# A change to a kernel

A Trainium2 kernel in raw Bass. Each change is traced through the code before it is run; then its result is given, and at the end why.

## The inputs

From the reference program:

~~~python
kernel_name = 'mk_xattn_ffn_d4_seqx_r8_94c0ba'
~~~

The reference program's inputs, by name, type and shape:

~~~text
x: float32 [32, 64, 128]
ctx_1024: float32 [32, 64, 128]
L0_xattn_ln1_g: float32 [128]
L0_xattn_ln1_b: float32 [128]
L0_xattn_ln2_g: float32 [128]
L0_xattn_ln2_b: float32 [128]
L0_xattn_Wq: float32 [128, 1024]
L0_xattn_Wkv: float32 [128, 2048]
L0_xattn_Wo: float32 [1024, 128]
L0_ffn_ln_gamma: float32 [128]
L0_ffn_ln_beta: float32 [128]
L0_ffn_fc1_q: int32 [128, 512]
L0_ffn_fc1_scales: float32 [1, 512]
L0_ffn_fc1_bias: float32 [512]
L0_ffn_fc2_q: int32 [512, 128]
L0_ffn_fc2_scales: float32 [4, 128]
L0_ffn_fc2_bias: float32 [128]
L1_xattn_Wq: float32 [128, 128]
L1_xattn_bq: float32 [128]
L1_xattn_Wk: float32 [128, 128]
L1_xattn_bk: float32 [128]
L1_xattn_Wv: float32 [128, 128]
L1_xattn_bv: float32 [128]
L1_xattn_Wo: float32 [128, 128]
L1_xattn_bo: float32 [128]
L1_ffn_w_r1: float32 [128, 32]
L1_ffn_b_r1: float32 [32]
L1_ffn_w_r2: float32 [32, 8]
L1_ffn_b_r2: float32 [8]
L1_ffn_w_h1: float32 [128, 32]
L1_ffn_b_h1: float32 [32]
L1_ffn_w_h2: float32 [32, 1]
L1_ffn_b_h2: float32 [1]
L1_ffn_expert_w1: float32 [8, 256, 64]
L1_ffn_expert_b1: float32 [8, 64]
L1_ffn_expert_w2: float32 [8, 64, 384]
L1_ffn_expert_b2: float32 [8, 384]
L1_ffn_w_s1: float32 [256, 64]
L1_ffn_b_s1: float32 [64]
L1_ffn_w_s2: float32 [64, 384]
L1_ffn_b_s2: float32 [384]
L1_ffn_shared_weight: float32 []
L1_ffn_w_f1: float32 [128, 256]
L1_ffn_b_f1: float32 [256]
L1_ffn_w_f2: float32 [256, 128]
L1_ffn_b_f2: float32 [128]
L1_ffn_integration_weight: float32 [128]
L1_ffn_mu: float32 [128]
L2_xattn_Wq: float32 [128, 128]
L2_xattn_bq: float32 [128]
L2_xattn_Wk: float32 [128, 128]
L2_xattn_bk: float32 [128]
L2_xattn_Wv: float32 [128, 128]
L2_xattn_bv: float32 [128]
L2_xattn_Wo: float32 [128, 128]
L2_xattn_bo: float32 [128]
L2_ffn_W_in: float32 [128, 512]
L2_ffn_b_in: float32 [512]
L2_ffn_W_out: float32 [512, 128]
L2_ffn_b_out: float32 [128]
L3_xattn_Wq: float32 [128, 128]
L3_xattn_bq: float32 [128]
L3_xattn_Wk: float32 [128, 128]
L3_xattn_bk: float32 [128]
L3_xattn_Wv: float32 [128, 128]
L3_xattn_bv: float32 [128]
L3_xattn_Wo: float32 [128, 128]
L3_xattn_bo: float32 [128]
L3_ffn_gate_w: float32 [8, 128]
L3_ffn_weight: float32 [8, 128, 128]
~~~

## The kernel

This version passes the check below. Parts that the changes do not touch are left out, as marked.

~~~python
from contextlib import ExitStack
import numpy as np
import concourse.bass as bass
from concourse import mybir
F32 = mybir.dt.float32
BF16 = mybir.dt.bfloat16
I32 = mybir.dt.int32
U32 = mybir.dt.uint32
ALU = mybir.AluOpType
ACT = mybir.ActivationFunctionType
AX = mybir.AxisListType
B, S, D = 32, 64, 128
# ... lines 13 to 17 left out
H0, DH0 = 16, 64
# ... lines 19 to 21 left out
F0 = 512
FC = F0 // P
E, HE = 8, 64
EC = E * HE // P
# ... lines 26 to 67 left out
    def before(self, job, t, more=0):
# ... lines 69 to 93 left out
ROWS, NROWS = pack([("f0_b2", D), ("a1_bo", D), ("a2_bo", D), ("a3_bo", D), ("f2_bo", D),
                    ("f0_s1", F0), ("f0_s2", FC * D), ("b_r2", E)])
W0, NW0 = pack([("q", 1024), ("k", 1024), ("v", 1024), ("o", 1024)])
WA, NWA = pack([(f"{a}{w}", D) for a in ("a1", "a2", "a3") for w in "qkvo"])
W1F, NW1F = pack([("e1x", 512), ("e1v", 512), ("e2", EC * 384), ("s1x", HE), ("s1v", HE), ("s2", 384),
                  ("r1", 32), ("r2", E), ("h1", 32), ("h2", P), ("f1", 256), ("f2", 256)])
W2F, NW2F = pack([("in", F0), ("out", F0)])
W3F, NW3F = pack([("gate", E), ("w", E * D)])
CONST, NCONST = pack([("ident", P), ("two", HE), ("head", H2), ("half", 2), ("iota", E), ("m1", P),
                      ("m2", S), ("m3", S), ("sel", EC * P), ("selw", 2 * P)])
def build(nc, A, out, stop=99):
    banks = Banks()
    ctx = ExitStack()
    with ctx:
# ... lines 108 to 126 left out
        w0q = sb("w0q", [P, 2, F0], I32)
# ... lines 128 to 145 left out
        sclA = sb("sclA", [P, H0, D])
        prjB = sb("prjB", [P, H0, D])
        f0w1 = sb("f0w1", [P, F0])
# ... lines 149 to 201 left out
        def sp_load_be2(sp):
            sp.wait_ge(zeroed, 1)
            for q in range(3):
                sp.dma_start(be2[32 * q:32 * q + E, :], A["b_e2"]).then_inc(loaded_be2, 16)
# ... lines 206 to 344 left out
        class Tail:
# ... lines 346 to 400 left out
            def turn(self, pe, t):
                norm, base = (normB, self.base2) if self.double else (normA, self.base)
                k = self.plan.bank("lnt", t)
                fill(pe, self.plan, "lnt", t)
                pe.wait_ge(norm.y_ready, t.times(1, base + 1))
                nc.tensor.transpose(ps(k, P), yln[:, t.n % 2, norm.i, :], ident).then_inc(full[k], 1)
# ... lines 407 to 432 left out
        q0T = carve(2 * H0 * P).rearrange("p (u b h q) -> p u b h q", u=2, b=2, h=H0)
# ... lines 434 to 436 left out
        u0T = carve(2 * H0 * P).rearrange("p (u h q) -> p u h q", u=2, h=H0)
# ... lines 438 to 443 left out
        def a0_pe(pe, step):
# ... lines 445 to 460 left out
            if t.valid(TILES):
# ... lines 462 to 465 left out
                for h in range(H0):
                    m = nc.tensor.matmul(ps(a0.bank("out", t), D), u0T[:, u, h, :], prjB[:, h, :], start=h == 0, stop=h == H0 - 1)
# ... lines 468 to 491 left out
            if t.valid(TILES):
                tail_a0.turn(pe, t)
# ... lines 494 to 555 left out
        def a0_dve(dve, step):
            t = step - 3
            if t.valid(TILES):
                for b in range(2):
                    filled(dve, a0, f"s{b}a", t)
                    filled(dve, a0, f"s{b}b", t)
                    nc.vector.tensor_reduce(negmax0[:, b, :], psum[:, 2 * b:2 * b + 2, :].rearrange("p a (g k) -> p (a g) k", g=4),
                                            AX.X, ALU.max, negate=True).then_inc(a0_max, 1)
# ... lines 564 to 647 left out
        def f0_pe(pe, step):
# ... lines 649 to 669 left out
            if t.valid(TILES):
                tail_f0.turn(pe, t)
# ... lines 672 to 708 left out
        def a1_pe(pe, step):
# ... lines 710 to 743 left out
            t = step - 4
            if t.valid(TILES):
                tail_a1.turn(pe, t)
            t = step - 1
            if t.valid(TILES):
                u, k = t.n % 2, a1.bank("pt", t)
                fill(pe, a1, "pt", t)
                pe.wait_ge(a1_probs, t.times(1, 1))
                nc.tensor.transpose(ps(k, P), p1[:, u, :], ident).then_inc(full[k], 1)
        def a1_act(act, step):
            t = step - 1
            if t.valid(TILES):
                u, k = t.n % 2, a1.bank("s", t)
                act.wait_ge(a1_max, t.times(1, 1))
                nc.scalar.activation(e1[:, u, :], ps(k, P), ACT.Exp, bias=sm1[:, u, 0:1], accum_out=sm1[:, u, 1:2]) \
                    .then_inc(free[k], 1)
            t = step
            if t.valid(TILES):
                u, k = t.n % 2, a1.bank("qk", t)
                if t.n == 0:
                    act.wait_ge(bqs_ready, 3)
                filled(act, a1, "qk", t)
                nc.scalar.activation(qk1[:, u, 0, :], ps(k, P), ACT.Identity, bias=bqs[:, 0:1], scale=D ** -0.5)
                nc.scalar.activation(qk1[:, u, 1, :], ps(k, P, P), ACT.Identity, bias=vec("a1_bk")).then_inc(free[k], 1)
            t = step - 4
            if t.valid(TILES):
                tail_a1.store(act, t)
            t = step - 1
            if t.valid(TILES):
                u, k = t.n % 2, a1.bank("pt", t)
                filled(act, a1, "pt", t)
                nc.scalar.activation(pT1[:, u, :], ps(k, P), ACT.Copy).then_inc(free[k], 1)
        def a1_dve(dve, step):
            t = step - 1
            if t.valid(TILES):
                u, k = t.n % 2, a1.bank("s", t)
                filled(dve, a1, "s", t)
                nc.vector.tensor_reduce(sm1[:, u, 0:1], ps(k, P), AX.X, ALU.max, negate=True).then_inc(a1_max, 1)
            t = step - 2
            if t.valid(TILES):
                u, k = t.n % 2, a1.bank("att", t)
                filled(dve, a1, "att", t)
                nc.vector.scalar_tensor_tensor(out=y1[:, u, :], in0=ps(k, P), scalar=vec("a1_bv"), in1=cols(lnT, t),
                                               op0=ALU.add, op1=ALU.add).then_inc(free[k], 1)
            t = step
            if t.valid(TILES):
                u, k = t.n % 2, a1.bank("v", t)
                filled(dve, a1, "v", t)
                nc.vector.tensor_copy(v1[:, u, :], ps(k, P)).then_inc(free[k], 1)
            t = step - 1
            if t.valid(TILES):
                u = t.n % 2
                stored(dve, a1, "s", t)
                nc.vector.reciprocal(sm1[:, u, 2:3], sm1[:, u, 1:2]).then_inc(a1_rsum, 1)
                dve.wait_ge(a1_rsum, t.times(1, 1))
                nc.vector.tensor_scalar(p1[:, u, :], e1[:, u, :], sm1[:, u, 2:3], None, ALU.mult).then_inc(a1_probs, 1)
            t = step - 3
            if t.valid(TILES):
                tail_a1.add(dve, t)
                tail_a1.apply(dve, t)
        def a1_pool(pool, step):
            t = step
            if t.valid(TILES):
                if t.n == 0:
                    have(pool, "cT")
                if t.n >= 2:
                    filled(pool, a1, "v", t - 2)
                pool.tensor_copy(ctile[:, t.n % 2, :], cols(cT, t)).then_inc(a1_ctile, 1)
            t = step - 3
            if t.valid(TILES):
                tail_a1.root(pool, t)
        pe_parts.append(lambda e: run_steps(e, TILES, 4, lambda s: a1_pe(e, s)))
        act_parts.append(lambda e: e.preload_act_table(ACT.Exp))
        act_parts.append(lambda e: run_steps(e, TILES, 4, lambda s: a1_act(e, s)))
        dve_parts.append(lambda e: run_steps(e, TILES, 4, lambda s: a1_dve(e, s)))
        pool_parts.append(lambda e: run_steps(e, TILES, 4, lambda s: a1_pool(e, s)))
        PAIRS = B * S // C1 // 2
        TC = C1 // P
        SRC = ("s", 0, 1)
        ITER = range(2)
# ... lines 824 to 839 stand in the diff
            return [(s, p) for s in SRC for p in parts(int(x[-1])) if (p == BETA) == (x[1] == "a")]
        JOBS = {"R": ["r1"], "L": ["lg"], "O": ["oh", "wt"], "W": ["cw0", "cw1"], "Z": ["xo"]}
        for it in ITER:
            JOBS[f"H{it}"] = [f"h{it}{c}" for c in range(EC)] + [f"hs{it}"]
            JOBS[f"M{it}"] = [f"m{it}{k}{c}" for k in range(2) for c in range(EC)]
            for x in (f"Ca{it}", f"Cb{it}"):
# ... lines 846 to 852 stand in the diff
        f1_X = carve(2 * C1).rearrange("p (n t) -> p n t", n=2)
        f1_V = carve(2 * C1).rearrange("p (n t) -> p n t", n=2)
        f1_H = carve(2 * EC * C1).rearrange("p (n c t) -> p n c t", n=2, c=EC)
        f1_Hm = carve(2 * 2 * EC * C1).rearrange("p (n k c t) -> p n k c t", n=2, k=2, c=EC)
        f1_bb = carve(2 * 3 * C1).rearrange("p (n s t) -> p n s t", n=2, s=3)
        f1_Hs = w0[:, 0:2 * C1].rearrange("p (n t) -> p n t", n=2)
        f1_cw = w0[:, 2 * C1:8 * C1].rearrange("p (n s t) -> p n s t", n=2, s=3)
        f1_tg = f1_H[:, :, 0:3, :]
        f1_ta = [sclA[:, 0:12, :].rearrange("p h d -> p (h d)").rearrange("p (s t) -> p s t", s=3),
                 prjB[:, 0:12, :].rearrange("p h d -> p (h d)").rearrange("p (s t) -> p s t", s=3)]
        f1_N = [sclA[:, 12:16, :].rearrange("p h d -> p (h d)"),
                prjB[:, 12:16, :].rearrange("p h d -> p (h d)")]
        f1_lb = sb("f1_lb", [P, 2, 3, C1])
        f1_lg = sb("f1_lg", [P, 2, TC, E])
        f1_m8 = sb("f1_m8", [P, 2, TC, 8])
        f1_ix = sb("f1_ix", [P, 2, TC, 8], U32)
        f1_ixf = sb("f1_ixf", [P, 2, TC, 2])
        f1_d = sb("f1_d", [P, 2, TC])
        f1_th = sb("f1_th", [P, 2, TC])
        f1_w = sb("f1_w", [P, 2, TC, 2])
        f1_ohT, f1_oh = over(ctx_tok, [2 * C1, 2 * TC * 96])
        f1_ohT = f1_ohT[0:96, :].bitcast(BF16).rearrange("p (n s t) -> p n s t", n=2, s=2)
        f1_oh = f1_oh.bitcast(BF16).rearrange("p (n i s e) -> p n i s e", n=2, i=TC, s=2)
        f1_wT = w0q[0:2, :, :].bitcast(F32)
        def s1(name):
            return [sem(f"f1_{name}{n}") for n in range(2)]
        f1_xin, f1_gap, f1_tanh, f1_weights, f1_onehot = (s1(x) for x in ("xin", "gap", "tanh", "weights", "onehot"))
        f1_clamped, f1_exped, f1_log, f1_err, f1_beta, f1_betaerr = (
            s1(x) for x in ("clamped", "exped", "log", "err", "beta", "betaerr"))
        f1_v, f1_xnext, f1_x = (s1(x) for x in ("v", "xnext", "x"))
        f1_chain = sem("f1_chain")
        CHAIN = 32
        def f1n(t, per, k):
            k += t.n // 2 * per
            return k if t.pair is None else t.pair * per + k
        def tiles_ready(eng, tail, t):
            eng.wait_ge(free[tail.plan.banks["lnt"][0]], t.times(TC, tail.plan.at["lnt", 0] + TC + 1))
        def w1(name, a=0, b=None, rows_=P):
            s0, n = W1F[name]
            return w1f[0:rows_, s0 + a:s0 + (n if b is None else b)]
        def f1_pe(pe, x, t):
            n = t.n % 2
            it = int(x[-1]) if x[-1].isdigit() else 0
            def start(job):
                fill(pe, f1, job, t)
                return f1.bank(job, t)
            if x == "R":
                k = start("r1")
                pe.wait_ge(f1_xin[n], f1n(t, 1, 1))
                nc.tensor.matmul(psum[0:32, k, :], w1("r1"), f1_X[:, n, :], start=True, stop=True).then_inc(full[k], 1)
            if x == "L":
                k = start("lg")
                stored(pe, f1, "r1", t)
                for i in range(TC):
                    m = nc.tensor.matmul(ps(k, E, E * i), f1_bb[0:32, n, 1, i * P:(i + 1) * P], w1("r2", rows_=32), start=True, stop=True)
                m.then_inc(full[k], 1)
            if x == "O":
                k = start("oh")
                pe.wait_ge(f1_onehot[n], f1n(t, 2, 2))
                bank = psum[0:96, k, :].bitcast(BF16)
                for s in range(2):
                    for i in range(TC):
                        m = nc.tensor.transpose(bank[:, (s * TC + i) * P:(s * TC + i + 1) * P], f1_oh[:, n, i, s, :], identb[:, :])
                m.then_inc(full[k], 1)
                k = start("wt")
                pe.wait_ge(f1_weights[n], f1n(t, 2, 2))
                for i in range(TC):
                    m = nc.tensor.transpose(psum[0:2, k, i * P:(i + 1) * P], f1_w[:, n, i, :], ident)
                m.then_inc(full[k], 1)
            if x == "W":
                stored(pe, f1, "wt", t)
                for s in range(2):
                    k = start(f"cw{s}")
                    nc.tensor.matmul(ps(k), mat(const, CONST, "selw")[0:2, s * P:(s + 1) * P], f1_wT[:, n, :], start=True, stop=True) \
                        .then_inc(full[k], 1)
            if x[0] == "H":
                if it == 0:
                    pe.wait_ge(f1_xin[n], f1n(t, 1, 1))
                else:
                    pe.wait_ge(f1_x[n], f1n(t, 2, 1))
                    pe.wait_ge(f1_v[n], f1n(t, 1, 1))
# ... lines 934 to 940 left out
                    m.then_inc(full[k], 1)
            if x[0] == "M":
                if it == 0:
                    stored(pe, f1, "oh", t)
                for s in range(2):
                    for c in range(EC):
                        k = start(f"m{it}{s}{c}")
                        nc.tensor.matmul(ps(k), selb[:, c, :], f1_ohT[:, n, s, :], start=True, stop=True).then_inc(full[k], 1)
            if x[0] == "C":
                for s, p in controls(x):
                    k = start(f"c{it}{s}{p}")
                    if s == "s":
                        stored(pe, f1, f"hs{it}", t)
                        m = nc.tensor.matmul(ps(k), w1("s2", p * D, (p + 1) * D, HE), f1_Hs[0:HE, n, :], start=True, stop=True)
                    else:
                        nc.tensor.matmul(ps(k), be2b[:, p * D:(p + 1) * D], f1_ohT[:, n, s, :], start=True, stop=False)
                        for c in range(EC):
                            if p == BETA:
                                stored(pe, f1, f"m{it}{s}{c}", t)
                            m = nc.tensor.matmul(ps(k), w1("e2", c * 384 + p * D, c * 384 + (p + 1) * D), f1_Hm[:, n, s, c, :],
                                                 start=False, stop=c == EC - 1)
                    m.then_inc(full[k], 1)
            if x[0] == "F":
                pe.wait_ge(f1_xnext[n], f1n(t, 2, it + 1))
                k = start(f"hh{it}")
                nc.tensor.matmul(psum[0:32, k, :], w1("h1"), f1_N[n], start=True, stop=True).then_inc(full[k], 1)
                for j in range(2):
                    k = start(f"f1{it}{j}")
                    nc.tensor.matmul(ps(k), w1("f1", j * P, (j + 1) * P), f1_N[n], start=True, stop=True).then_inc(full[k], 1)
            if x[0] == "G":
                k = start(f"ha{it}")
                stored(pe, f1, f"hh{it}", t)
                nc.tensor.matmul(ps(k), w1("h2", rows_=32), f1_bb[0:32, n, 0, :], start=True, stop=True).then_inc(full[k], 1)
                k = start(f"f2{it}")
                for j in range(2):
                    stored(pe, f1, f"f1{it}{j}", t)
                    m = nc.tensor.matmul(ps(k), w1("f2", j * D, (j + 1) * D), f1_bb[:, n, 1 + j, :], start=j == 0, stop=j == 1)
                m.then_inc(full[k], 1)
            if x == "Z":
                k = start("xo")
                pe.wait_ge(f1_x[n], f1n(t, 2, 2))
                for i in range(TC):
                    m = nc.tensor.transpose(ps(k, P, i * P), f1_X[:, n, i * P:(i + 1) * P], ident)
                m.then_inc(full[k], 1)
        def f1_act(act, x, t):
            n = t.n % 2
            it = int(x[-1]) if x[-1].isdigit() else 0
            def take(job):
                filled(act, f1, job, t)
                return f1.bank(job, t)
            if x == "R":
                k = take("r1")
                nc.scalar.activation(f1_bb[0:32, n, 1, :], psum[0:32, k, :], ACT.Gelu, bias=vec("b_r1")[0:32, :]).then_inc(free[k], 1)
            if x == "L":
                act.wait_ge(f1_gap[n], f1n(t, 1, 1))
                nc.scalar.activation(f1_th[:, n, :], f1_d[:, n, :], ACT.Tanh, scale=0.5).then_inc(f1_tanh[n], 1)
            if x == "O":
                k = take("oh")
                nc.scalar.activation(f1_ohT[:, n, :, :].rearrange("p s t -> p (s t)"), psum[0:96, k, :].bitcast(BF16), ACT.Copy) \
                    .then_inc(free[k], 1)
                k = take("wt")
                nc.scalar.activation(f1_wT[:, n, :], psum[0:2, k, :], ACT.Copy).then_inc(free[k], 1)
            if x == "W":
                for s in range(2):
                    k = take(f"cw{s}")
                    nc.scalar.activation(f1_cw[:, n, 1 + s, :], ps(k), ACT.Identity, scale=dv("omsw")).then_inc(free[k], 1)
            if x[0] == "H":
                for c in range(EC):
                    k = take(f"h{it}{c}")
                    nc.scalar.activation(f1_H[:, n, c, :], ps(k), ACT.Gelu, bias=vec("b_e1", c)).then_inc(free[k], 1)
                k = take(f"hs{it}")
                nc.scalar.activation(f1_Hs[0:HE, n, :], psum[0:HE, k, :], ACT.Gelu, bias=vec("b_s1")[0:HE, :]).then_inc(free[k], 1)
            if x[0] == "C":
                for s, p in controls(x):
                    i = SRC.index(s)
                    k = take(f"c{it}{s}{p}")
                    if p == BETA:
                        m = nc.scalar.activation(f1_bb[:, n, i, :], ps(k), ACT.Identity, bias=vec("b_s2", BETA) if s == "s" else 0.0)
                    else:
                        o = f1_tg[:, n, i, :] if p == GATE else f1_ta[n][:, i, :]
# ... lines 1021 to 1027 stand in the diff
                act.wait_ge(f1_exped[n], f1n(t, 2, it + 1))
                nc.scalar.activation(f1_lb[:, n, :, :], f1_lb[:, n, :, :], ACT.Ln, bias=1.0).then_inc(f1_log[n], 1)
                act.preload_act_table(ACT.Gelu)
            if x[0] == "F":
                k = take(f"hh{it}")
                nc.scalar.activation(f1_bb[0:32, n, 0, :], psum[0:32, k, :], ACT.Gelu, bias=vec("b_h1")[0:32, :]).then_inc(free[k], 1)
                for j in range(2):
                    k = take(f"f1{it}{j}")
                    nc.scalar.activation(f1_bb[:, n, 1 + j, :], ps(k), ACT.Gelu, bias=vec("b_f1", j)).then_inc(free[k], 1)
            if x[0] == "G":
                k = take(f"ha{it}")
                nc.scalar.activation(f1_lb[:, n, 0, :], ps(k), ACT.Tanh, bias=dv("hbh2"), scale=0.5).then_inc(free[k], 1)
        def f1_dve(dve, x, t, chain):
            n = t.n % 2
            it = int(x[-1]) if x[-1].isdigit() else 0
            def link(m):
                chain[0] += 1
                m.then_inc(f1_chain, 1)
                dve.wait_ge(f1_chain, chain[0] if t.pair is None else t.pair * CHAIN + chain[0])
            if x == "L":
                k = f1.bank("lg", t)
                filled(dve, f1, "lg", t)
                b_r2 = mat(rows, ROWS, "b_r2").unsqueeze(1).to_broadcast((P, TC, E))
                nc.vector.tensor_tensor(f1_lg[:, n, :, :], ps(k, TC * E).rearrange("p (i e) -> p i e", i=TC), b_r2, ALU.add) \
                    .then_inc(free[k], 1)
                stored(dve, f1, "lg", t)
                carry(dve, "dve")
                for i in range(TC):
                    m = nc.vector.max(f1_m8[:, n, i, :], f1_lg[:, n, i, :])
                link(m)
                nc.vector.tensor_tensor(f1_d[:, n, :], f1_m8[:, n, :, 1], f1_m8[:, n, :, 0], ALU.subtract).then_inc(f1_gap[n], 1)
                for i in range(TC):
                    m = nc.vector.max_index(f1_ix[:, n, i, :], f1_m8[:, n, i, :], f1_lg[:, n, i, :])
                link(m)
                link(nc.vector.tensor_copy(f1_ixf[:, n, :, :], f1_ix[:, n, :, 0:2]))
                iota = mat(const, CONST, "iota").unsqueeze(1).unsqueeze(1).to_broadcast((P, TC, 3, E))
                for s in range(2):
                    o = f1_oh[:, n, :, s, :].rearrange("p i (r e) -> p i r e", r=3)[:, :, :, 0:E]
                    ix = f1_ixf[:, n, :, s:s + 1].unsqueeze(3).to_broadcast((P, TC, 3, E))
                    nc.vector.tensor_tensor(o, iota, ix, ALU.is_equal).then_inc(f1_onehot[n], 1)
                dve.wait_ge(f1_tanh[n], f1n(t, 1, 1))
                for s, sign in ((0, -0.5), (1, 0.5)):
                    nc.vector.tensor_scalar(f1_w[:, n, :, s], f1_th[:, n, :], sign, 0.5, ALU.mult, ALU.add).then_inc(f1_weights[n], 1)
            if x[0] == "M":
                for s in range(2):
                    for c in range(EC):
                        k = f1.bank(f"m{it}{s}{c}", t)
                        if s == 0:
                            stored(dve, f1, f"h{it}{c}", t)
                        filled(dve, f1, f"m{it}{s}{c}", t)
                        nc.vector.tensor_tensor(f1_Hm[:, n, s, c, :], f1_H[:, n, c, :], ps(k), ALU.mult).then_inc(free[k], 1)
            if x[:2] == "Ca":
                if it == 0:
                    dve.wait_ge(f1_xin[n], f1n(t, 1, 1))
                else:
                    dve.wait_ge(f1_x[n], f1n(t, 2, 1))
                nc.vector.tensor_scalar(f1_N[n], f1_X[:, n, :], -1.0, vec("mu"), ALU.mult, ALU.add).then_inc(f1_err[n], 1)
# ... lines 1085 to 1091 stand in the diff
                if it:
                    v = f1_V[:, n, :].unsqueeze(1).to_broadcast((P, 3, C1))
                    link(nc.vector.scalar_tensor_tensor(out=f1_ta[n], in0=f1_ta[n], scalar=1.0, in1=v, op0=ALU.add, op1=ALU.mult))
                dve.wait_ge(f1_log[n], f1n(t, 2, it + 1))
                nc.vector.tensor_tensor(f1_lb[:, n, :, :], f1_bb[:, n, :, :], f1_lb[:, n, :, :], ALU.max).then_inc(f1_beta[n], 1)
                dve.wait_ge(f1_betaerr[n], f1n(t, 2, it + 1))
                if it:
                    link(nc.vector.scalar_tensor_tensor(out=f1_lb[:, n, :, :], in0=f1_ta[n], scalar=0.5, in1=f1_lb[:, n, :, :],
                                                        op0=ALU.mult, op1=ALU.add))
                link(nc.vector.tensor_tensor(f1_lb[:, n, :, :], f1_lb[:, n, :, :], f1_cw[:, n, :, :], ALU.mult))
                link(nc.vector.scalar_tensor_tensor(out=f1_tg[:, n, :, :], in0=f1_tg[:, n, :, :], scalar=1.0, in1=f1_lb[:, n, :, :],
                                                    op0=ALU.add, op1=ALU.mult))
                link(nc.vector.tensor_tensor(f1_tg[:, n, 0, :], f1_tg[:, n, 0, :], f1_tg[:, n, 1, :], ALU.add))
                link(nc.vector.tensor_tensor(f1_tg[:, n, 0, :], f1_tg[:, n, 0, :], f1_tg[:, n, 2, :], ALU.add))
                nc.vector.scalar_tensor_tensor(out=f1_N[n], in0=f1_tg[:, n, 0, :], scalar=0.05, in1=f1_X[:, n, :],
                                               op0=ALU.mult, op1=ALU.add).then_inc(f1_xnext[n], 1)
                if it == 0:
                    link(nc.vector.tensor_tensor(f1_V[:, n, :], f1_lb[:, n, 0, :], f1_lb[:, n, 1, :], ALU.add))
                    nc.vector.tensor_tensor(f1_V[:, n, :], f1_V[:, n, :], f1_lb[:, n, 2, :], ALU.add).then_inc(f1_v[n], 1)
            if x[0] == "G":
                k = f1.bank(f"f2{it}", t)
                filled(dve, f1, f"f2{it}", t)
                if it == 0:
                    dve.wait_ge(f1_v[n], f1n(t, 1, 1))
                nc.vector.tensor_scalar(f1_lb[:, n, 1, :], ps(k), vec("b_f2"), dv("hiw"), ALU.add, ALU.mult).then_inc(free[k], 1)
                stored(dve, f1, f"f2{it}", t)
                stored(dve, f1, f"ha{it}", t)
                link(nc.vector.scalar_tensor_tensor(out=f1_lb[:, n, 1, :], in0=f1_lb[:, n, 0, :], scalar=1.0, in1=f1_lb[:, n, 1, :],
                                                    op0=ALU.add, op1=ALU.mult))
                nc.vector.tensor_tensor(f1_X[:, n, :], f1_X[:, n, :], f1_lb[:, n, 1, :], ALU.add).then_inc(f1_x[n], 1)
            if x == "Z":
                k = f1.bank("xo", t)
                filled(dve, f1, "xo", t)
                nc.vector.tensor_tensor(cols(x_tok, t, C1), cols(x_tok, t, C1), ps(k), ALU.add).then_inc(free[k], 1)
        def f1_pool(pool, x, t):
            n = t.n % 2
# ... lines 1128 to 1134 stand in the diff
                err = f1_N[n].unsqueeze(1).to_broadcast((P, 3, C1))
                pool.tensor_tensor(f1_lb[:, n, :, :], f1_lb[:, n, :, :], err, ALU.mult).then_inc(f1_betaerr[n], 1)
            if x == "Z":
                filled(pool, f1, "xo", t)
        def f1_run(engine, stage):
            chain = [0]
            for x, n in BEFORE:
                stage(x, At(n), chain)
            start = chain[0]
            with engine.Fori(0, PAIRS - 1) as pair:
                for x, n in BODY:
                    stage(x, At(n, pair), chain)
            assert chain[0] - start in (0, CHAIN), chain
            chain[0] = start + (PAIRS - 1) * (chain[0] - start)
            for x, n in AFTER:
                stage(x, At(n), chain)
        n1 = banks.plan([("lnt", 7, 1)], TILES, 1)
        tail_f1 = Tail(n1, [mat(rows, ROWS, "a2_bo")])
        def n1_dve(dve, step):
            t = step
            if t.valid(TILES):
                if t.n == 0:
                    f1_over(dve)
                normA.stats(dve, xt(t), t, tail_f1.base)
                tail_f1.apply(dve, t)
        def n1_pool(pool, step):
            t = step
            if t.valid(TILES):
                tail_f1.root(pool, t)
                tail_f1.add_bias(pool, t)
        def f1_dve_setup(dve):
            dve.wait_ge(f1_derived_ready, 1)
            nc.vector.memset(f1_oh, 0.0)
            for n in range(2):
                nc.vector.tensor_scalar(f1_cw[:, n, 0, :], f1_cw[:, n, 0, :], 0.0, dv("sw"), ALU.mult, ALU.add)
        def f1_pe_first(pe):
            have(pe, "w1f")
            pe.wait_ge(f1_derived_ready, 2)
        pe_parts.append(f1_pe_first)
        pe_parts.append(lambda e: f1_run(e, lambda x, t, c: f1_pe(e, x, t)))
        act_parts.append(lambda e: e.wait_ge(f1_derived_ready, 1))
        act_parts.append(lambda e: e.preload_act_table(ACT.Gelu))
        act_parts.append(lambda e: f1_run(e, lambda x, t, c: f1_act(e, x, t)))
        dve_parts.append(f1_dve_setup)
        dve_parts.append(lambda e: f1_run(e, lambda x, t, c: f1_dve(e, x, t, c)))
        pool_parts.append(lambda e: f1_run(e, lambda x, t, c: f1_pool(e, x, t)))
        pe_parts.append(lambda e: run_steps(e, TILES, 1, lambda s: (s - 1).valid(TILES) and tail_f1.turn(e, s - 1)))
        act_parts.append(lambda e: run_steps(e, TILES, 1, lambda s: (s - 1).valid(TILES) and tail_f1.store(e, s - 1)))
        dve_parts.append(lambda e: run_steps(e, TILES, 1, lambda s: n1_dve(e, s)))
        pool_parts.append(lambda e: run_steps(e, TILES, 1, lambda s: n1_pool(e, s)))
        def f1_over(eng):
            for n in range(2 * PAIRS - 2, 2 * PAIRS):
                stored(eng, f1, "xo", At(n))
        def sp_load_later(sp):
            f1_over(sp)
            for name, dst, src in LATER:
                sp.dma_start(dst, src).then_inc(loaded[name], 16)
        sp_parts.append(sp_load_later)
        PAIR2 = H2 // 2
        used["n"] = 0
        qm = carve(2 * 2 * H2 * S).rearrange("p (u b h q) -> p u b h q", u=2, b=2, h=H2)
        Vx = carve(2 * 2 * D).rearrange("p (u b d) -> p u b d", u=2, b=2)
        q2 = carve(2 * P).rearrange("p (u q) -> p u q", u=2)
        kT2 = carve(2 * P).rearrange("p (u k) -> p u k", u=2)
        vT2 = carve(2 * 2 * P).rearrange("p (u b r k) -> p u b r k", u=2, b=2, r=2)
        e2 = carve(2 * 2 * PAIR2 * S).rearrange("p (u b g k) -> p u b g k", u=2, b=2, g=PAIR2)
        pT2 = carve(2 * 4 * P).rearrange("p (b j q) -> p b j q", b=2, j=4)
        o2 = carve(2 * 2 * D).rearrange("p (u b d) -> p u b d", u=2, b=2)
        oT2 = carve(P)
        max2 = carve(2 * PAIR2).rearrange("p (b g) -> p b g", b=2)
        sum2 = carve(2 * PAIR2).rearrange("p (b g) -> p b g", b=2)
        rsum2 = carve(2 * PAIR2).rearrange("p (b g) -> p b g", b=2)
        rsm2 = carve(2 * PAIR2 * 2).rearrange("p (g r) -> p g r", r=2)
        def attention(n, before, bias):
            a = banks.plan([("s0", 0, 2), ("s1", 1, 2), ("av", 4, 4), ("vt", 5, 2), ("out", 6, 6), ("cb", 5, 5),
                            ("qkv", 6, 0), ("t0", 2, 3), ("t1", 3, 3), ("lnt", 7, 8)], TILES, 8)
            tail = Tail(a, bias)
            cleared, spread, maxed, exped, summed, inverted, masked, scaled = (
                sem(f"a{n}_{x}") for x in ("cleared", "spread", "max", "exp", "sum", "rsum", "masked", "scaled"))
            def on_pe(pe, step):
# ... lines 1215 to 1279 left out
                if t.valid(TILES):
                    tail.turn(pe, t)
# ... lines 1282 to 1321 left out
            def on_dve(dve, step):
                t = step - 2
                if t.valid(TILES):
                    for b in range(2):
                        k = a.bank(f"s{b}", t)
                        filled(dve, a, f"s{b}", t)
                        nc.vector.tensor_reduce(max2[:, b, :], ps(k).rearrange("p (g k) -> p g k", g=PAIR2), AX.X, ALU.max).then_inc(maxed, 1)
# ... lines 1329 to 1340 left out
                if t.valid(TILES):
                    dve.wait_ge(exped, t.times(2, 2))
                    nc.vector.tensor_reduce(sum2, e2[:, t.n % 2, :, :, :], AX.X, ALU.add).then_inc(summed, 1)
# ... lines 1344 to 1406 left out
        win2 = carve(F0)
        win2t = carve(F0).rearrange("p (c k) -> p c k", c=FC)
        wout2 = carve(F0).rearrange("p (c d) -> p c d", c=FC)
# ... lines 1410 to 1425 left out
        def f2_dve_first(dve):
# ... lines 1427 to 1431 left out
            def top(name, plan, job, done):
                k = plan.bank(job, T0)
                filled(dve, plan, job, T0)
                nc.vector.tensor_reduce(sm(name)[0:1, :], psum[0:1, k, 0:P], AX.X, ALU.max).then_inc(done, 1)
# ... lines 1436 to 1446 left out
            for name, w, inv, scale in (("in", win2t, "win_inv", "win_scale"), ("out", wout2, "wout_inv", "wout_scale")):
                raw = mat(w2f, W2F, name).rearrange("p (c k) -> p c k", c=FC)
                link(nc.vector.tensor_reduce(sm(inv), raw, AX.X, ALU.max, apply_absolute_value=True))
# ... lines 1450 to 1462 left out
            nc.vector.tensor_reduce(sm("x_max"), lnT[:, :], AX.X, ALU.max, apply_absolute_value=True).then_inc(f2_xmax, 1)
# ... lines 1464 to 1470 left out
            for i in range(CHUNKS):
                for c in range(FC):
                    stored(dve, f2h, f"h{i}{c}", T0)
                m = nc.vector.tensor_reduce(sm("h_maxes", FC * i, FC), hid2[:, :, i * C1:(i + 1) * C1], AX.X, ALU.max,
                                            apply_absolute_value=True)
            link(m)
            nc.vector.tensor_reduce(sm("h_max"), sm("h_maxes"), AX.X, ALU.max).then_inc(f2_hmax, 1)
# ... lines 1478 to 1515 left out
        def f2_pe(pe, step):
# ... lines 1517 to 1525 left out
            if t.valid(TILES):
                tail_f2.turn(pe, t)
# ... lines 1528 to 1566 left out
        prod3 = carve(2 * E * D).rearrange("p (u e d) -> p u e d", u=2, e=E)
        y3 = carve(2 * D).rearrange("p (u d) -> p u d", u=2)
        lg3, m3, w3, oh3 = (carve(TILES * E).rearrange("p (t e) -> p t e", e=E) for _ in range(4))
        ix3 = carve(TILES * E).bitcast(U32).rearrange("p (t e) -> p t e", e=E)
# ... lines 1571 to 1574 left out
        def f3_pe_first(pe):
# ... lines 1576 to 1578 left out
            for n in range(TILES):
                m = nc.tensor.matmul(ps(4, E, n * E), lnT[:, n * P:(n + 1) * P], mat(w3f, W3F, "gate"), start=True, stop=True)
# ... lines 1581 to 1584 left out
        def f3_dve_first(dve):
# ... lines 1586 to 1591 left out
            nc.vector.tensor_copy(lg3, ps(4, TILES * E)).then_inc(free[4], 1)
# ... lines 1593 to 1605 left out
            iota = mat(const, CONST, "iota").unsqueeze(1).to_broadcast((P, TILES, E))
            for k, (o, w) in enumerate(((w3, w03), (oh3, w13))):
                link(nc.vector.tensor_tensor(o, iota, ixf3[:, :, k:k + 1].to_broadcast((P, TILES, E)), ALU.is_equal))
                link(nc.vector.tensor_tensor(o, o, w.unsqueeze(2).to_broadcast((P, TILES, E)), ALU.mult))
# ... lines 1610 to 1626 left out
        def f3_dve(dve, step):
            t = step - 1
            if t.valid(TILES):
# ... lines 1630 to 1634 left out
                w = w3[:, t.n, :] if t.pair is None else w3.rearrange("p t e -> p (t e)")[:, bass.ds(t.times(E), E)]
                nc.vector.tensor_tensor(prod3[:, u, :, :], psum[:, 2 * u:2 * u + 2, :].rearrange("p a (e d) -> p (a e) d", d=D),
                                        w.unsqueeze(2).to_broadcast((P, E, D)), ALU.mult).then_inc(f3_scaled, 1)
# ... lines 1638 to 1706 left out
def _constants():
# ... lines 1708 to 1716 left out
    return _columns(CONST, NCONST, {
        "ident": np.eye(P), "two": (p[:, None] % S == np.arange(S)[None, :]), "head": (p[:, None] // DH2 == np.arange(H2)[None, :]),
        "half": (p[:, None] // S == np.arange(2)[None, :]), "iota": np.tile(np.arange(E), (P, 1)),
# ... lines 1720 to 1723 left out
def kernel(**i):
# ... lines 1725 to 1740 left out
    e1 = i[f1 + "expert_w1"].transpose(1, 0, 2).reshape(2 * D, E * HE)
    arrays = {
# ... lines 1743 to 1749 left out
        "wa": _columns(WA, NWA, {f"{n}{w}": i[f"{a}W{w}"].T for n, a in (("a1", a1), ("a2", a2), ("a3", a3)) for w in "qkvo"}),
        "w1f": _columns(W1F, NW1F, {
            "e1x": e1[:D], "e1v": e1[D:], "e2": _chunks(i[f1 + "expert_w2"].reshape(E * HE, 3 * D), EC),
# ... lines 1753 to 1757 left out
        "w3f": _columns(W3F, NW3F, {"gate": i["L3_ffn_gate_w"].T, "w": i["L3_ffn_weight"].transpose(1, 0, 2).reshape(D, E * D)}),
# ... lines 1759 to 1771 left out
~~~

## The check

Each version is built for the chip and then run in the instruction-level simulator with its race detector on. The run must end, and the outputs must be finite and agree with the reference within bounds. A version can fail by a data race, a semaphore race, a deadlock, NaN or inf, wrong values, a read of memory that it has not written, or a refusal by the build. The simulator fills memory that was never written with NaN and refuses most reads of bytes that still belong to an earlier tile.

## Change 1, to the kernel above

~~~diff
--- before.py
+++ after.py
@@ -824,16 +824,18 @@
         ALPHA, BETA, GATE = range(3)
         def parts(it):
             return (BETA, GATE) if it == 0 else (ALPHA, BETA, GATE)
-        FIRST = ["X", "R", "H0", "L", "O", "W", "M0", "Ca0"]
-        SECOND = ["H1", "M1", "Ca1"]
-        def pair_stages(n, following):
-            a, b, c = n, n + 1, n + 2
-            return ([(x, b) for x in FIRST] + [("F0", a), ("G0", a), ("Cb0", b)]
-                    + [(x, a) for x in SECOND] + [("F0", b), ("G0", b), ("Cb1", a)]
-                    + [(x, b) for x in SECOND] + [("F1", a), ("G1", a), ("Z", a), ("Cb1", b)]
-                    + ([(x, c) for x in FIRST] if following else []) + [("F1", b), ("G1", b), ("Z", b)]
-                    + ([("Cb0", c)] if following else []))
-        BEFORE = [(x, 0) for x in FIRST + ["Cb0"]]
+        def turn(new, it, old, it_old):
+            return ([(x, new) for x in (("R", "H0", "L") if it == 0 else ("H1",))] + [(f"D{it_old}", old)]
+                    + [(x, new) for x in (("O", "W", "M0") if it == 0 else ("M1",))] + [(f"E{it_old}", old)]
+                    + [(f"Ca{it}", new), (f"Cb{it}", new)] + [(f"F{it_old}", old), (f"G{it_old}", old)])
+        def pair_stages(a, following):
+            b = a + 1
+            stages = turn(b, 0, a, 0) + turn(a, 1, b, 0) + turn(b, 1, a, 1) + [("Z", a)]
+            if following:
+                return stages + [("X", a + 2)] + turn(a + 2, 0, b, 1) + [("Z", b), ("X", a + 3)]
+            return stages + [(x, b) for x in ("D1", "E1", "F1", "G1", "Z")]
+        OWN = ["R", "H0", "L", "O", "W", "M0", "Ca0", "Cb0", "F0", "G0", "H1", "M1", "Ca1", "Cb1", "F1", "G1", "Z"]
+        BEFORE = [("X", 0), ("X", 1)] + [(x, 0) for x in OWN[:8]]
         BODY = pair_stages(0, True)
         AFTER = pair_stages(2 * (PAIRS - 1), False)
         def controls(x):
@@ -846,7 +848,6 @@
                 JOBS[x] = [f"c{it}{s}{p}" for s, p in controls(x)]
             JOBS[f"F{it}"] = [f"hh{it}", f"f1{it}0", f"f1{it}1"]
             JOBS[f"G{it}"] = [f"ha{it}", f"f2{it}"]
-        OWN = FIRST + ["F0", "G0", "Cb0"] + SECOND + ["F1", "G1", "Z", "Cb1"]
         places = {(job, n): 4 * n + i % 4 for n in range(2) for i, job in enumerate(j for x in OWN for j in JOBS.get(x, []))}
         f1 = banks.plan_chunks(JOBS, places, BEFORE, BODY, AFTER, PAIRS)
         used["n"] = 0
@@ -1021,7 +1022,7 @@
                         bias = (dv("hbg") if p == GATE else dv("hba")) if s == "s" else 0.0
                         m = nc.scalar.activation(o, ps(k), ACT.Tanh, bias=bias, scale=0.5)
                     m.then_inc(free[k], 1)
-            if x[:2] == "Cb":
+            if x[0] == "D":
                 act.preload_act_table_set("natural_log_exp_and_others")
                 act.wait_ge(f1_clamped[n], f1n(t, 2, it + 1))
                 nc.scalar.activation(f1_lb[:, n, :, :], f1_lb[:, n, :, :], ACT.Exp).then_inc(f1_exped[n], 1)
@@ -1085,7 +1086,7 @@
                 for s in SRC:
                     stored(dve, f1, f"c{it}{s}{BETA}", t)
                 nc.vector.tensor_scalar(f1_lb[:, n, :, :], f1_bb[:, n, :, :], 40.0, None, ALU.min).then_inc(f1_clamped[n], 1)
-            if x[:2] == "Cb":
+            if x[0] == "E":
                 for s in SRC:
                     for p in parts(it):
                         stored(dve, f1, f"c{it}{s}{p}", t)
@@ -1128,7 +1129,7 @@
             if x == "X":
                 tiles_ready(pool, tail_a1, t)
                 pool.tensor_copy(f1_X[:, n, :], cols(lnT, t, C1)).then_inc(f1_xin[n], 1)
-            if x[:2] == "Cb":
+            if x[0] == "E":
                 it = int(x[-1])
                 pool.wait_ge(f1_err[n], f1n(t, 2, it + 1))
                 pool.wait_ge(f1_beta[n], f1n(t, 2, it + 1))
~~~

### Trace

1. Hunks in order.
   - Hunk 1 replaces `FIRST`/`SECOND` by `turn`, `pair_stages` and `OWN`. `BEFORE` is now X0, X1, R..M0, Ca0, Cb0 of chunk 0. It alters the stage order on all engines.
   - Hunk 2 drops the old `OWN`, so `places` (banks 4n + i%4) is numbered from the new job order.
   - Hunk 3 (ScalarE) moves Exp/Ln on `f1_lb` from Cb to D.
   - Hunk 4 (VectorE) moves the combine step from Cb to E: it touches `f1_ta`, `f1_tg`, `f1_lb`, `f1_N`, `f1_V`, `f1_beta`, `f1_xnext`, `f1_v`.
   - Hunk 5 (GpSimd) moves the err multiply from Cb to E.

2. Unrolled order, a=0, b=1, c=2.
   - turn(b,0,a,0): R b, H0 b, L b, D0 a, O b, W b, M0 b, E0 a, Ca0 b, Cb0 b, F0 a, G0 a.
   - turn(a,1,b,0): H1 a, D0 b, M1 a, E0 b, Ca1 a, Cb1 a, F0 b, G0 b.
   - turn(b,1,a,1): H1 b, D1 a, M1 b, E1 a, Ca1 b, Cb1 b, F1 a, G1 a; then Z a.
   - X c, turn(c,0,b,1), Z b, X 3.
   - `PAIRS = 32*64/512/2` = 2, assuming C1 = 512 (one full fp32 bank), so the loop makes one trip. `AFTER` handles chunks 2 and 3 and ends with D1, E1, F1, G1, Z of 3. Every chunk receives each stage once.

3. Does the chain count still fit `assert chain[0] - start in (0, CHAIN)`? Per chunk, L has 3 links, E0 has 4+1 = 5, E1 has 2+4 = 6, G0 and G1 one each: 16. The body holds L b, L c, E0 a, E0 b, E1 a, E1 b and four G stages: 32. The assert holds.

4. Do the new names route correctly? `it = int(x[-1])` gives 0 or 1 for D and E. PE has no D or E branch, and `JOBS.get(x, [])` gives none in `places`, as for X. In `BEFORE`, `OWN[:8]` is R, H0, L, O, W, M0, Ca0, Cb0. No stage name collides.

5. Deadlock? All engines follow one stage list. D waits for `f1_clamped` from the earlier Ca. E on VectorE waits for `f1_log` from the earlier D and `f1_betaerr` from the same E, where GpSimd first needs `f1_beta`, incremented above that wait. F waits for `f1_xnext` from the earlier E. Every printed wait points backwards or within its stage, with no loop inside a stage.

6. Is X overwritten too soon? Z on GpSimd does `filled(pool, f1, "xo", t)` before X c, so PE has finished its transposes of `f1_X[:, 0]`. X 3 follows Z b likewise. R b waits for `f1_xin[1]` >= 1, which X1 supplies. Whether X1's earlier write meets arena bytes of a preceding phase depends on lines left out.

7. `f1_tg` overlays `f1_H[:, :, 0:3]`. ScalarE writes it in Cb; VectorE reads H in M. PE's Ca executes `stored(pe, f1, f"m{it}{s}{c}", t)` for all eight jobs before any Cb matmul, and ScalarE waits for Cb's `full`. Closed. Writing H1 over `f1_tg` waits, through PE, for `f1_x` from G0.

8. `f1_bb`: F's Gelu writes over the BETA values. VectorE's `ALU.max` read finished before `f1_betaerr`, which precedes `f1_xnext`, for which PE's F waits. Closed by `pe.wait_ge(f1_xnext[n], ...)`.

9. `f1_lb` in G. ScalarE writes `f1_lb[:, n, 0, :]` with Tanh after `take("ha0")`. In E0, VectorE, after the instruction incrementing `f1_xnext`, still issues `link(nc.vector.tensor_tensor(f1_V[:, n, :], f1_lb[:, n, 0, :], f1_lb[:, n, 1, :], ALU.add))`. That reads the same 512 columns. What makes ScalarE's write wait for this read?

10. Trace back from ScalarE's G0 a. `take("ha0")` needs PE's G0 matmul. PE waited there for `stored hh0` (a ScalarE release) and for the bank. PE's F0 a waited for `f1_xnext[0]` >= 1, which is incremented before the V add, not after it. `f1_v`, which does follow the add, is waited for by PE only in H1 and by VectorE in G, both on other paths from this Tanh.

11. Do bank waits help? In `OWN`, i is: M0 11-18, Ca0 19-21, Cb0 22-24, F0 25-27, G0 28-29. ha0 (28, bank 0) follows job 24, freed by ScalarE. hh0 (25, bank 1) follows 21, f100 (26) follows 22, f101 (27) follows 23: all ScalarE. None is freed by VectorE.

12. Do b's stages between E0 a and G0 a help? On VectorE only Ca0 b lies there, and it increments `f1_err[1]` and `f1_clamped[1]`. GpSimd takes the first in E0 b and ScalarE takes the second in D0 b, both after G0 a. PE's Ca0 b waits for M0 b's multiplies, but VectorE issued M0 b before E0 a. ScalarE's Ca0 and Cb0 wait only for `full`. No path leaves VectorE after the V add and reaches ScalarE before the Tanh.

13. In the original order, Cb0 a preceded all of b's `FIRST`, M0 b included. PE's Ca0 b waited for those VectorE multiplies, issued after the linked V add, and F0/G0 a came later. That incidental order carried the protection; moving M0 b before E0 a removes it. The Trainium skill's architecture overview says engines run independently and synchronize only through semaphores, so stage position on a different queue orders nothing.

14. Is it repeated? For b: M1 a precedes E0 b, and between E0 b and G0 b only Ca1 a runs on VectorE, with its signals consumed later. So the same gap exists, and again for chunks 2 and 3. For it = 1 there is no V add, so G1 is free of it. The second add reads `f1_lb[:, n, 2, :]`, which the Tanh does not touch.

15. Remaining places: `f1_cw`, `f1_ohT`, `f1_N`, `f1_ta` and `f1_wT` are indexed by n, and `new` and `old` always have opposite parity. For each n, the next chunk's reuse comes through xo, X and `f1_xin`. No second break appears in the printed lines.

16. Forecast: the values would probably be right in time, since F and G take several matmuls and activations while the V add follows `f1_xnext` at once. Yet nothing orders ScalarE's Tanh write of `f1_lb[:, n, 0, :]` after VectorE's read of it in E0. The race detector should report that first, at chunk 0; the arena question in step 6 is the lesser doubt.

Verdict before the run: it fails with a data race (chance of passing: 11 in 100).

### Result

The version failed with a data race.

~~~text
RaceCondition: Single-core race (core 0)
WRITE(f1_lb) without proper synchronization with prior op READ(f1_lb) which is DVE instruction #711, but this WRITE is only synchronized with DVE instructions through #710.
Prior Instruction I-6531 : DVE TensorTensor out=[dt.float32@arena_set+1024:[[17920, 128], [1, 512]]] in=[dt.float32@f1_lb_set:[[3072, 128], [1, 512]], dt.float32@f1_lb_set+512:[[3072, 128], [1, 512]]] op=AluOpType.add  update:S[f1_chain]++1
Current Instruction I-4569 : ACT Activation wait:S[bank_full0]>=49 out=[dt.float32@f1_lb_set:[[3072, 128], [1, 512]]] in=[dt.float32@psum_set:[[4096, 128], [1, 512]], dt.float32@derived_set+4:[[8, 128], [1, 1]], 0.5, 0] func=ActivationFunctionType.Tanh  update:S[bank_free0]++1
~~~

## Trying a fix

Step 9 found it, and steps 10 to 13 the missing order: the READ, DVE #711, is chunk 0's first `f1_V` add; the Tanh's WRITE reaches only #710. ScalarE must wait in G0 for `f1_v`, which follows the linked add; this keeps the new stage order and delays neither PE's F0 nor `f1_xnext`.

~~~diff
--- before.py
+++ after.py
@@ -1037,4 +1037,6 @@
                     nc.scalar.activation(f1_bb[:, n, 1 + j, :], ps(k), ACT.Gelu, bias=vec("b_f1", j)).then_inc(free[k], 1)
             if x[0] == "G":
+                if it == 0:
+                    act.wait_ge(f1_v[n], f1n(t, 1, 1))
                 k = take(f"ha{it}")
                 nc.scalar.activation(f1_lb[:, n, 0, :], ps(k), ACT.Tanh, bias=dv("hbh2"), scale=0.5).then_inc(free[k], 1)
~~~

`f1_v[n]` rises once per chunk, after the add that reads `f1_lb[:, n, 0, :]`, so `f1n(t, 1, 1)` orders the Tanh for all four chunks. The increment lies in E0, which needs nothing from G0, so no cycle arises; the next one needs ScalarE's later D0. `f1_chain` and the bank counts stay as they were. The smaller risk is a second race, in later chunks or in left-out arena lines, that the first one hid. Chance of passing: 88 in 100.

The patched version passed the check.

The run bears out that ScalarE's Tanh lacked an order after the V add, and no second race showed; the patched version was not run on a chip. The patch cures the fault and keeps the new stage order. Its wait also covers the second V add, whose bytes the Tanh does not touch, so it gives up the Tanh's overlap with that add. The try's "must" is too strict: a signal raised by the first V add alone would also have ordered the Tanh.

## Why change 1 failed

The deciding rule is the one in the Trainium skill's architecture overview: engines run in parallel and only semaphores order them. Before the change, M0 of the other chunk (M1 for odd chunks) followed the linked add on VectorE, and PE's next Ca waited for those multiplies ahead of F0 and G0. A chip therefore has the same hazard, though the add probably runs first in time; not run there.

The trace in hindsight. Steps 9 to 13 decided it, and they hold. So do the recounts: 32 links per body, `ha0` as job 28 in bank 0 after job 24, one loop trip.

The message confirms the pair and bank 0. The patched version's pass settles, in the simulator, that steps 5, 6 and 15 hid no second failure. Step 14's repeats are cured by the same wait.

Step 2 assumed C1 = 512, which the message bears out: 512 elements per access, and an `f1_lb` row of 3072 = 2 x 3 x 512. Step 6's arena doubt rested on left-out lines.

To carry over. When software-pipeline stages are reordered, list for each overwritten buffer the last read or write on each other engine and check that some signal raised by that access, or by a later compute instruction of the same engine, reaches the writer, directly or through other engines. A semaphore raised one instruction earlier does not count, and a wait in another chunk's stage may have been the only cover.
